# A change to a kernel

A Trainium2 kernel in Tile for eight cores. Each change is traced through the code before it is run; then its result is given, and at the end why.

## The inputs

From the reference program:

~~~python
kernel_name = 'mk_cond_seq_d2_seqx_r2_dd6e07'
~~~

The reference program's inputs, by name, type and shape, before any split over the cores:

~~~text
x: bfloat16 [8, 1024, 512]
cond_2048: bfloat16 [8, 1024]
mask_BxS_ff1: bfloat16 [8, 1024]
L0_cond_norm_w: bfloat16 [512]
L0_cond_norm_b: bfloat16 [512]
L0_cond_q_w: bfloat16 [512, 512]
L0_cond_q_b: bfloat16 [512]
L0_cond_k_w: bfloat16 [512, 512]
L0_cond_k_b: bfloat16 [512]
L0_cond_v_w: bfloat16 [512, 512]
L0_cond_v_b: bfloat16 [512]
L0_cond_emb_w: bfloat16 [1024, 1024]
L0_cond_emb_b: bfloat16 [1024]
L0_cond_sb_norm_w: bfloat16 [512]
L0_cond_sb_norm_b: bfloat16 [512]
L0_cond_out_w: bfloat16 [512, 512]
L0_cond_out_b: bfloat16 [512]
L1_cond_ln_g: bfloat16 [512]
L1_cond_ln_b: bfloat16 [512]
L1_cond_ada_w: bfloat16 [1536, 1024]
L1_cond_ada_b: bfloat16 [1536]
L1_cond_in_proj_w: bfloat16 [2048, 512]
L1_cond_conv_w: bfloat16 [1024, 4]
L1_cond_conv_b: bfloat16 [1024]
L1_cond_x_proj_w: bfloat16 [96, 1024]
L1_cond_dt_proj_w: bfloat16 [1024, 64]
L1_cond_dt_proj_b: bfloat16 [1024]
L1_cond_A_log: bfloat16 [1024, 16]
L1_cond_D_param: bfloat16 [1024]
L1_cond_out_proj_w: bfloat16 [512, 1024]
~~~

## The kernel

This version passes the check below. Parts that the changes do not touch are left out, as marked.

~~~python
import concourse.bass as bass
import concourse.tile as tile
from concourse import mybir
BF = mybir.dt.bfloat16
F32 = mybir.dt.float32
I32 = mybir.dt.int32
ALU = mybir.AluOpType
ACTF = mybir.ActivationFunctionType
AX = mybir.AxisListType
T = 1024
D = 512
# ... lines 12 to 25 stand in the diff
    ax = ("core_a", "core_b", "hbm")
    return {
        "x": (ax, None, None),
        "cond_2048": (ax, None),
        "mask_BxS_ff1": (ax, None),
    }
def kernel(tc, ins, outs):
    nc = tc.nc
    out_d = outs[0]
    V, S, G, PE, SY = nc.vector, nc.scalar, nc.gpsimd, nc.tensor, nc.sync
    from contextlib import ExitStack
    with ExitStack() as es:
        cp = es.enter_context(tc.sbuf_pool(name="const", bufs=1))
        at = es.enter_context(tc.sbuf_pool(name="attn", bufs=2))
        pS = es.enter_context(tc.tile_pool(name="pS", bufs=2, space=bass.MemoryType.PSUM))
        pB = es.enter_context(tc.tile_pool(name="pB", bufs=2, space=bass.MemoryType.PSUM))
        pY = es.enter_context(tc.tile_pool(name="pY", bufs=1, space=bass.MemoryType.PSUM))
        pG = es.enter_context(tc.tile_pool(name="pG", bufs=2, space=bass.MemoryType.PSUM))
        dr = es.enter_context(tc.tile_pool(name="dram", bufs=2, space=bass.MemoryType.DRAM))
# ... lines 45 to 59 left out
        su = su_cm.__enter__()
        wk = su
        xs = su.tile([128, 8, D], BF, name="xs", bufs=1)
        x_r = ins["x"].rearrange("b (s p) d -> (b p) s d", p=128)
# ... lines 64 to 66 left out
        def ld_rows(grp, items, eng):
            r0 = 0
            for k, n in items:
                rows[k] = (grp, r0, n)
                if k in ("cond_2048", "mask_BxS_ff1"):
                    eng.dma_start(out=vrow[r0:r0 + n, grp, :], in_=ins[k].rearrange("b (r c) -> (b r) c", c=128))
                elif k in ("L0_cond_q_b", "L0_cond_k_b"):
                    eng.dma_start(out=vrow[r0:r0 + 5, grp, 0:96], in_=ins[k][0:480].rearrange("(r c) -> r c", c=96))
                    eng.dma_start(out=vrow[r0 + 5:r0 + 6, grp, 0:32], in_=ins[k][480:512].rearrange("(r c) -> r c", c=32))
                else:
                    eng.dma_start(out=vrow[r0:r0 + n, grp, :], in_=ins[k].rearrange("(r c) -> r c", c=128))
                r0 += n
            return r0
        NR = [ld_rows(0, [("L0_cond_norm_w", 4), ("L0_cond_norm_b", 4)], S)]
        for s in range(4):
            SY.dma_start(out=xs[:, 2 * s:2 * s + 2, :], in_=x_r[:, 2 * s:2 * s + 2, :])
        NR.append(ld_rows(1, [("L0_cond_k_b", 6), ("L0_cond_q_b", 6), ("mask_BxS_ff1", 8)], G))
        wk_ = su.tile([128, 4, D], BF, name="wk_", bufs=1)
        S.dma_start(out=wk_[:], in_=ins["L0_cond_k_w"].rearrange("(k p) e -> p k e", p=128))
        wq_ = su.tile([128, 4, D], BF, name="wq_", bufs=1)
        S.dma_start(out=wq_[:], in_=ins["L0_cond_q_w"].rearrange("(k p) e -> p k e", p=128))
        wv = su.tile([128, 4, D], BF, name="wv", bufs=1)
        SY.dma_start(out=wv[:], in_=ins["L0_cond_v_w"].rearrange("(k p) e -> p k e", p=128))
        mrow = su.tile([128, T], BF, name="mrow", bufs=1)
        SY.dma_start(out=mrow[:], in_=ins["mask_BxS_ff1"].rearrange("b t -> (b t)").partition_broadcast(128))
        ident = cp.tile([128, 128], BF, name="ident")
# ... lines 93 to 99 stand in the diff
        V.memset(vbrow[:], 0.0)
        SY.dma_start(out=vbrow[0:1, :], in_=ins["L0_cond_v_b"].rearrange("(o e) -> o e", o=1))
        NR.append(ld_rows(2, [("cond_2048", 8), ("L0_cond_sb_norm_w", 4), ("L0_cond_sb_norm_b", 4), ("L0_cond_emb_b", 8),
                          ("L1_cond_ln_g", 4), ("L1_cond_ln_b", 4), ("L1_cond_ada_b", 12), ("L1_cond_D_param", 8)], G))
        embw = su.tile([128, 8, DI], BF, name="embw", bufs=1)
        ew_r = ins["L0_cond_emb_w"].rearrange("(k p) e -> p k e", p=128)
        for c in range(2):
            SY.dma_start(out=embw[:, 4 * c:4 * c + 4, :], in_=ew_r[:, 4 * c:4 * c + 4, :])
        wo = cp.tile([128, 4, D], BF, name="wo")
        SY.dma_start(out=wo[:], in_=ins["L0_cond_out_w"].rearrange("(k p) e -> p k e", p=128))
        obrow = cp.tile([128, D], BF, name="obrow")
        V.memset(obrow[:], 0.0)
        SY.dma_start(out=obrow[0:1, :], in_=ins["L0_cond_out_b"].rearrange("(o e) -> o e", o=1))
        cbrow = cp.tile([128, DI], BF, name="cbrow")
        G.memset(cbrow[:], 0.0)
        SY.dma_start(out=cbrow[0:1, :], in_=ins["L1_cond_conv_b"].rearrange("(o e) -> o e", o=1))
        cw = cp.tile([128, 8, 4], BF, name="cw")
        SY.dma_start(out=cw[:], in_=ins["L1_cond_conv_w"].rearrange("(e p) k -> p e k", p=128))
        al = cp.tile([128, 8, N], BF, name="al")
        SY.dma_start(out=al[:], in_=ins["L1_cond_A_log"].rearrange("(e p) n -> p e n", p=128))
        cbc = su.tile([128, DI], BF, name="cbc", bufs=1)
# ... lines 121 to 127 stand in the diff
        G.memset(kT[96:97, :, :].rearrange("p h t -> p (h t)"), 1.0)
        G.memset(qz[:].rearrange("p h t -> p (h t)"), 0.0)
        G.memset(qz[96:98, :, :].rearrange("p h t -> p (h t)"), 1.0)
        czs = su.tile([16, T], BF, name="czs", bufs=1)
        V.memset(czs[:], 0.0)
        cz = dr.tile([16, T], BF, name="cz", tag="cz", bufs=1)
        SY.dma_start(out=cz[:], in_=czs[:])
        blk3 = su.tile([96, 3], BF, name="blk3", bufs=1)
# ... lines 136 to 141 stand in the diff
            t = at.tile([128, 8], F32, name=name + "_t", tag="rs_t")
            V.tensor_scalar(v[:, :n], var_ap, 1e-5, None, ALU.add)
            V.tensor_scalar(y[:, :n].bitcast(I32), v[:, :n].bitcast(I32), 1, None, ALU.arith_shift_right)
            V.tensor_scalar(y[:, :n].bitcast(I32), y[:, :n].bitcast(I32), -1.0, float(0x5F3759DF), ALU.mult, ALU.add)
            for _ in range(2):
                V.tensor_tensor(t[:, :n], y[:, :n], y[:, :n], ALU.mult)
                V.scalar_tensor_tensor(t[:, :n], t[:, :n], -0.5, v[:, :n], ALU.mult, ALU.mult)
                V.scalar_tensor_tensor(y[:, :n], t[:, :n], 1.5, y[:, :n], ALU.add, ALU.mult)
            return y
        ET = mybir.EngineType
        man = tc.manual_schedule(engines={ET.PE, ET.Activation, ET.DVE})
        man.__enter__()
        st = su.tile([128, 8, 6], F32, name="st0", bufs=1)
        mv0 = su.tile([128, 8, 2], F32, name="mv0", bufs=1)
        xh = su.tile([128, 8, D], BF, name="xh", bufs=1)
        xT = su.tile([128, 4, T], BF, name="xT", bufs=1)
        for c in range(2):
            for s in range(4 * c, 4 * c + 4):
                V.bn_stats(st[:, s, :], xs[:, s, :])
# ... lines 161 to 175 left out
        def x_tr(c):
            for k in range(4):
                pt = gen0([128, 4, 128], BF, "xTp")
# ... lines 179 to 181 left out
                src = pt[:].rearrange("p s t -> p (s t)")
# ... lines 183 to 187 left out
        def qk_proj(t, half):
            m = 96 if t < 5 else 32
            for w, o, which in ((wk_, kT, 0), (wq_, qT, 1)):
                ps = gen0([96, 512], F32, "qkp")
                for k in range(4):
                    PE.matmul(ps[0:m, :], w[:, k, 96 * t:96 * t + m], xT[:, k, 512 * half:512 * half + 512],
                              start=(k == 0), stop=(k == 3))
                dst = o[0:m, t, 512 * half:512 * half + 512]
                if which == 0:
                    S.activation(dst, ps[0:m, :], ACTF.Identity, bias=kb[0:m, t:t + 1])
                else:
                    V.tensor_scalar(dst, ps[0:m, :], qb[0:m, t:t + 1], None, ALU.add)
        va = cp.tile([128, 8, H, 33], BF, name="va")
        def v_proj(s):
            ps = gen0([128, 512], F32, "vp")
            for k in range(4):
                PE.matmul(ps[:], xT[:, k, 128 * s:128 * s + 128], wv[:, k, :], start=(k == 0), stop=False)
            PE.matmul(ps[:], sel[:, 0:128], vbrow[:], start=False, stop=True)
            src = ps[:].rearrange("p (h c) -> p h c", c=32)
            if s % 2 == 0:
                V.tensor_scalar(va[:, s, :, 0:32], src, mv_[:, s:s + 1], None, ALU.mult)
            else:
                S.activation(va[:, s, :, 0:32], src, ACTF.Copy, scale=mv_[:, s:s + 1])
            G.tensor_copy(va[:, s, :, 32:33], mw[:, s:s + 1].unsqueeze(2).broadcast_to((128, H, 1)))
        sqp = pY.tile([128, 2, 6, 8, 3], F32, name="sqp", tag="yps")
# ... lines 213 to 219 stand in the diff
                    S.activation(sq[:], o[0:96, t, :], ACTF.Square)
        def norms(t):
            for w in range(2):
                for s in range(8):
                    PE.matmul(sqp[:, w, t, s, :], sqs[t, w][:, 128 * s:128 * s + 128], blk3[:],
                              start=(t == 0 and w == 0 and s == 0), stop=True, skip_group_check=True)
        vec_group(0, S)
# ... lines 227 to 237 left out
        mmax = cp.tile([128, 1], F32, name="mmax")
# ... lines 239 to 269 left out
        def affine(name, wv_, bv_, sc, sh, half):
# ... lines 271 to 276 left out
            V.tensor_tensor(b[:], b[:], sh, ALU.add)
# ... lines 278 to 281 left out
        cwf = cp.tile([128, 8, 4], F32, name="cwf")
        V.tensor_scalar(cwf[:], cw[:], 0.5, None, ALU.mult)
        cdg = cp.tile([128, 8, 4, 128], BF, name="cdg")
        ddg = cp.tile([128, 8, 128], BF, name="ddg")
        dpar = vec("L1_cond_D_param")
        for e in range(8):
            for k in range(4):
                G.tensor_scalar(cdg[:, e, k, :], ident[:], cwf[:, e, k:k + 1], 1.0, ALU.mult, ALU.mult)
            G.tensor_scalar(ddg[:, e, :], ident[:], dpar[:, e:e + 1], 1.0, ALU.mult, ALU.mult)
        nA = cp.tile([128, 8, N], F32, name="nA")
        S.activation(nA[:], al[:], ACTF.Exp)
        V.tensor_scalar(nA[:], nA[:], -1.0, None, ALU.mult)
        hl = cp.tile([128, 8, N], F32, name="hl")
        halo = cp.tile([128, 8, 3], BF, name="halo")
# ... lines 296 to 343 stand in the diff
            mb = su.tile([1, T], F32, name="mb", bufs=1)
            V.tensor_scalar(mb[:], mrow[0:1, :], mmax[0:1, :], 1.0e6, ALU.subtract, ALU.mult)
            mbb = su.tile([1, T], BF, name="mbb", bufs=1)
            V.tensor_copy(mbb[:], mb[:])
            for t in range(6):
                SY.dma_start(out=kT[97:98, t, :], in_=mbb[:])
            V.memset(mw[:], 1.0)
            V.tensor_copy(mv_[:], vec("mask_BxS_ff1"))
# ... lines 352 to 361 stand in the diff
                            sp = gen([128, 512], F32, "smx")
# ... lines 363 to 369 stand in the diff
                ct = gen([16, 128], BF, "ctp")
                PE.transpose(ct[:], cmb[:, s, :], ident[:])
# ... lines 372 to 387 stand in the diff
        wdt = cp.tile([128, 8, 128], BF, name="wdt")
        wop = cp.tile([128, 8, D], BF, name="wop")
        adv = cp.tile([128, 12], F32, name="adv")
        ctb = su.tile([128, DI], BF, name="ctb", bufs=1)
        def p_cond():
            V.tensor_scalar(chalf[:], vec("cond_2048"), 0.5, None, ALU.mult)
            S.activation(cth[:], chalf[:], ACTF.Tanh)
            V.scalar_tensor_tensor(cb_[:], cth[:], 1.0, chalf[:], ALU.add, ALU.mult)
            S.activation(ctb[:], cbc[:], ACTF.Tanh, scale=0.5)
            V.scalar_tensor_tensor(ctb[:], ctb[:], 1.0, cbc[:], ALU.add, ALU.mult)
        def p_emb():
            eps_ = gen([128, 8], F32, "embps")
            for e in range(8):
                for k in range(8):
                    PE.matmul(eps_[:, e:e + 1], embw[:, k, 128 * e:128 * e + 128], cb_[:, k:k + 1],
                              start=(k == 0), stop=(k == 7))
            V.tensor_tensor(ev[:], eps_[:], vec("L0_cond_emb_b"), ALU.add)
# ... lines 405 to 419 left out
        def p_small():
            nt = su.tile([96, DI], BF, name="xpn", bufs=1)
            SY.dma_start(out=nt[:], in_=ins["L1_cond_x_proj_w"][:, :])
            pt = gen([128, 8, 96], BF, "wtp2")
# ... lines 424 to 430 left out
            pt = gen([128, 8, 128], BF, "wtp3")
# ... lines 432 to 435 left out
        def p_wop(j):
# ... lines 437 to 439 left out
            pt = gen([128, 8, 128], BF, "wtp4")
# ... lines 441 to 443 left out
        prep = [p_cond, p_emb]
        prep += [lambda c=c, j=j: p_ada(c, j) for c in range(6) for j in range(2)]
        prep += [lambda e=e: p_wip(e) for e in range(16)]
        prep += [p_small]
        prep += [lambda j=j: p_wop(j) for j in range(4)]
        def attn_run(i, rate):
# ... lines 450 to 452 left out
            while todo or live:
                for g in list(live):
                    try:
                        next(g)
                    except StopIteration:
                        live.remove(g)
                acc += rate() if callable(rate) else rate
                while todo and acc >= 1.0:
                    acc -= 1.0
                    g = attn_unit(*todo.pop(0))
                    next(g)
                    live.append(g)
                yield
        done = k = 0
# ... lines 467 to 473 stand in the diff
        while done < len(prep):
            prep[done]()
            done += 1
        s0a, s0b = s0["ab"]
        s1a, s1b = s0["ab1"]
# ... lines 479 to 493 stand in the diff
            live = list(gens)
            while live:
                for g in list(live):
                    try:
                        next(g)
                    except StopIteration:
                        live.remove(g)
                if live:
                    yield
        def staggered(gens, gap):
            todo, live, n = list(gens), [], 0
            while todo or live:
                for g in list(live):
                    try:
                        next(g)
                    except StopIteration:
                        live.remove(g)
                if todo and n % gap == 0:
                    g = todo.pop(0)
                    try:
                        next(g)
                        live.append(g)
                    except StopIteration:
                        pass
                n += 1
                if todo or live:
                    yield
# ... lines 521 to 544 stand in the diff
                V.scalar_tensor_tensor(hT[:, k, :], th[:], 1.0, xh_[:], ALU.add, ALU.mult)
            yield from staggered([l0t(k) for k in range(4)], 1)
            yield
            def l0b(s):
                ps = genf([128, D], F32, "ops")
                for k in range(4):
                    PE.matmul(ps[:], hT[:, k, 128 * s:128 * s + 128], wo[:, k, :], start=(k == 0), stop=False)
# ... lines 552 to 643 stand in the diff
                yield
                S.activation(df, df, ACTF.Exp)
                yield
                S.activation(df, df, ACTF.Ln, bias=1.0)
                yield
# ... lines 649 to 762 stand in the diff
                else:
                    ps = gen([128, D], F32, "fps")
                    for e in range(8):
                        PE.matmul(ps[:], b["yz"][:, e, 128 * s:128 * s + 128], wop[:, e, :], start=(e == 0), stop=(e == 7))
                yield
# ... lines 768 to 774 stand in the diff
                    with tc.collective(replica_groups=[list(range(8))], shared_outs=[every[:]], sems=1) as cc:
# ... lines 776 to 782 stand in the diff
                        yield
        def chain(*gens):
            for g in gens:
                yield from g
                yield
        def idle(n):
            for _ in range(n):
                yield
        rate_now = [R0]
        def attn_all():
# ... lines 793 to 801 stand in the diff
                        next(g)
# ... lines 803 to 835 stand in the diff
~~~

## The check

Each version is built for the chip and then run in the instruction-level simulator with its race detector on. The run must end, and the outputs must be finite and agree with the reference within bounds. A version can fail by a data race, a semaphore race, a deadlock, NaN or inf, wrong values, a read of memory that it has not written, or a refusal by the build. The simulator fills memory that was never written with NaN and refuses most reads of bytes that still belong to an earlier tile. Tile gives a tile its slot at its first write; tiles of one tag take their slots in the order in which the code first writes them, while other ready work may be reordered; a deadlock over slots is found when the kernel is built.

## Change 1, to the kernel above

~~~diff
--- before.py
+++ after.py
@@ -12,14 +12,14 @@
 H = 16
 DI = 1024
 N = 16
-TB = 256
-NB = T // TB
-NS = TB // 128
-NG = 4
+BLOCKS = [128, 256, 256, 256, 128]
+OFFS = [sum(BLOCKS[:i]) for i in range(len(BLOCKS))]
+NB = len(BLOCKS)
+TBM = 256
 SAFE = 3600.0
 BIG = 1.0e36
 DA_LEAD = 3
-R0, R1, R2 = 1.2, 2.0, 1.1
+R0, R1, R2 = 1.2, 1.6, 1.1
 CB = 5
 EV = 2
 def input_shard_spec():
@@ -93,7 +93,7 @@
         V.memset(ident[:], 1.0)
         G.affine_select(out=ident[:], in_=ident[:], pattern=[[1, 128]], base=0, channel_multiplier=-1,
                         compare_op=ALU.is_equal, fill=0.0)
-        sel = cp.tile([128, TB], BF, name="sel")
+        sel = cp.tile([128, TBM], BF, name="sel")
         V.memset(sel[:], 0.0)
         V.memset(sel[0:1, :], 1.0)
         vbrow = su.tile([128, D], BF, name="vbrow", bufs=1)
@@ -121,7 +121,7 @@
         SY.dma_start(out=cbc[:], in_=ins["cond_2048"].rearrange("b t -> (b t)").partition_broadcast(128))
         kT = cp.tile([98, 6, T], BF, name="kT")
         qT = cp.tile([96, 6, T], BF, name="qT")
-        qz = cp.tile([98, H, TB], BF, name="qz")
+        qz = cp.tile([98, H, TBM], BF, name="qz")
         V.memset(kT[0:96, 5, :], 0.0)
         V.memset(qT[0:96, 5, :], 0.0)
         G.memset(kT[96:98, :, :].rearrange("p h t -> p (h t)"), 0.0)
@@ -136,6 +136,12 @@
         V.memset(blk3[:], 0.0)
         for a in range(3):
             V.memset(blk3[32 * a:32 * a + 32, a:a + 1], 1.0)
+        ipns = []
+        for e in range(4):
+            ipn = su.tile([128, 4, D], BF, name="ipn", tag="ipn", bufs=4)
+            SY.dma_start(out=ipn[:], in_=ins["L1_cond_in_proj_w"][512 * e:512 * e + 512, :].rearrange(
+                "(j p) d -> p j d", p=128))
+            ipns.append(ipn)
         def rstd_of(var_ap, n, name):
             v = at.tile([128, 8], F32, name=name + "_v", tag="rs_v")
             y = at.tile([128, 8], F32, name=name + "_y", tag="rs_y", bufs=4)
@@ -213,7 +219,7 @@
         sqs = {}
         def squares(t):
             for w, o in ((0, qT), (1, kT)):
-                sq = sqs[t, w] = su.tile([96, T], BF, name="sq", tag="sq", bufs=4)
+                sq = sqs[t, w] = su.tile([96, T], BF, name="sq", tag="sq", bufs=3)
                 if w == 0:
                     V.tensor_tensor(sq[:], o[0:96, t, :], o[0:96, t, :], ALU.mult)
                 else:
@@ -296,48 +302,50 @@
         G.memset(halo[:], 0.0)
         ybuf = {}
         nt_of = (6, 5, 5)
-        def fill_q(t0):
+        def fill_q(t0, tb):
             for a in range(3):
-                V.tensor_copy(qz[32 * a:32 * a + 32, a:a + 3 * nt_of[a] - 2:3, :],
-                              qT[32 * a:32 * a + 32, 0:nt_of[a], t0:t0 + TB])
+                V.tensor_copy(qz[32 * a:32 * a + 32, a:a + 3 * nt_of[a] - 2:3, 0:tb],
+                              qT[32 * a:32 * a + 32, 0:nt_of[a], t0:t0 + tb])
+            SY.dma_start(out=qz[96:97, :, 0:tb], in_=cz[:, t0:t0 + tb].rearrange("(o h) t -> o h t", o=1))
         HG = 7
         def attn_prep(i):
-            ybuf[i] = at.tile([128, NS, D], BF, name=f"y{i}", tag="y", bufs=1)
-            fill_q(i * TB)
-            SY.dma_start(out=qz[96:97, :, :], in_=cz[:, i * TB:i * TB + TB].rearrange("(o h) t -> o h t", o=1))
+            ybuf[i] = at.tile([128, 2, D], BF, name=f"y{i}", tag="y", bufs=1)
+            fill_q(OFFS[i], BLOCKS[i])
         cur = {}
         def attn_unit(i, h, mg):
+            tb = BLOCKS[i]
+            ns, gm = tb // 128, 512 // tb
             hh = h % HG
             nh = min(HG, H - (h - hh))
             pool, tag = (pB, "b") if i == 0 and mg % 2 == 1 else (pS, "S")
-            sp = pool.tile([128, 2, TB], F32, name="sps", tag=tag)
-            for g in range(2):
-                m = 2 * mg + g
-                PE.matmul(sp[:, g, :], kT[:, h // 3, 128 * m:128 * m + 128], qz[:, h, :], start=True, stop=True)
-            yield
-            pe = at.tile([128, 2, TB], BF, name="pexp", tag="pexp", bufs=5)
+            sp = pool.tile([128, gm, tb], F32, name="sps", tag=tag)
+            for g in range(gm):
+                m = gm * mg + g
+                PE.matmul(sp[:, g, :], kT[:, h // 3, 128 * m:128 * m + 128], qz[:, h, 0:tb], start=True, stop=True)
+            yield
+            pe = at.tile([128, gm, tb], BF, name="pexp", tag="pexp", bufs=5)
             S.activation(pe[:], sp[:], ACTF.Exp)
             yield
             yield
             if hh == 0 and mg == 0:
-                cur["ps"] = pY.tile([128, NS, HG, 33], F32, name="yps", tag="yps")
+                cur["ps"] = pY.tile([128, ns, HG, 33], F32, name="yps", tag="yps")
             yp = cur["ps"]
-            for g in range(2):
-                m = 2 * mg + g
-                for s in range(NS):
+            for g in range(gm):
+                m = gm * mg + g
+                for s in range(ns):
                     PE.matmul(yp[:, s, hh, :], pe[:, g, 128 * s:128 * s + 128], va[:, m, h, :],
                               start=(hh == 0 and m == 0 and s == 0), stop=(m == 7), skip_group_check=True)
-            if hh == nh - 1 and mg == 3:
+            if hh == nh - 1 and mg == 8 // gm - 1:
                 h0 = h - hh
                 y = ybuf[i]
-                rd = at.tile([128, NS, HG], F32, name="rden", tag="rden")
+                rd = at.tile([128, ns, HG], F32, name="rden", tag="rden")
                 V.reciprocal(rd[:, :, 0:nh], yp[:, :, 0:nh, 32])
-                for s in range(NS):
+                for s in range(ns):
                     V.tensor_tensor(y[:, s, 32 * h0:32 * (h0 + nh)].rearrange("p (h c) -> p h c", c=32),
                                     yp[:, s, 0:nh, 0:32], rd[:, s, 0:nh].unsqueeze(2).broadcast_to((128, nh, 32)),
                                     ALU.mult)
         def attn_list(i):
-            return [(i, h, mg) for h in range(H) for mg in range(4)]
+            return [(i, h, mg) for h in range(H) for mg in range(BLOCKS[i] // 64)]
         man.__exit__(None, None, None)
         fv = nc.values_load(flagi[0:1, 0:1], min_val=0, max_val=1)
         with tc.If(fv > 0):
@@ -352,10 +360,9 @@
             for s in range(8):
                 v_proj(s)
             cm = su.tile([128, 8, 16], F32, name="cm", bufs=1)
-            for i in range(NB):
-                fill_q(i * TB)
-                SY.dma_start(out=qz[96:97, :, :], in_=cz[:, i * TB:i * TB + TB].rearrange("(o h) t -> o h t", o=1))
-                for s in range(NS):
+            for i in range(4):
+                fill_q(i * TBM, TBM)
+                for s in range(2):
                     for h in range(H):
                         m2 = su.tile([128, 2], F32, name="m2", tag="m2")
                         for half in range(2):
@@ -363,7 +370,7 @@
                             PE.matmul(sp[:], qz[:, h, 128 * s:128 * s + 128], kT[:, h // 3, 512 * half:512 * half + 512],
                                       start=True, stop=True)
                             V.reduce_max(m2[:, half:half + 1], sp[:], AX.X)
-                        V.tensor_tensor(cm[:, NS * i + s, h:h + 1], m2[:, 0:1], m2[:, 1:2], ALU.max)
+                        V.tensor_tensor(cm[:, 2 * i + s, h:h + 1], m2[:, 0:1], m2[:, 1:2], ALU.max)
             cmb = su.tile([128, 8, 16], BF, name="cmb", bufs=1)
             V.tensor_scalar(cmb[:], cm[:], -1.0, None, ALU.mult)
             for s in range(8):
@@ -372,16 +379,10 @@
                 V.tensor_copy(czs[:, 128 * s:128 * s + 128], ct[:])
             SY.dma_start(out=cz[:], in_=czs[:])
         wip = cp.tile([128, 4, 2 * DI], BF, name="wip")
-        ipns = {}
         def p_wip(e):
-            if e % 4 == 0:
-                ipn = su.tile([128, 4, D], BF, name="ipn", tag="ipn", bufs=3)
-                SY.dma_start(out=ipn[:], in_=ins["L1_cond_in_proj_w"][128 * e:128 * e + 512, :].rearrange(
-                    "(j p) d -> p j d", p=128))
-                ipns["t"] = ipn
             pt = gen([128, 4, 128], BF, "wtp")
             for k in range(4):
-                PE.transpose(pt[:, k, :], ipns["t"][:, e % 4, 128 * k:128 * k + 128], ident[:])
+                PE.transpose(pt[:, k, :], ipns[e // 4][:, e % 4, 128 * k:128 * k + 128], ident[:])
             dst = wip[:, :, 128 * e:128 * e + 128]
             V.tensor_scalar(dst, pt[:], 1.0 if e < 8 else 0.5, None, ALU.mult)
         wxp = cp.tile([128, 8, 96], BF, name="wxp")
@@ -467,7 +468,7 @@
         with tc.manual_schedule(engines={ET.PE, ET.Activation}):
             for _ in attn_run(0, 1):
                 k += 1
-                want = min(len(prep), len(prep) * k // 64)
+                want = min(len(prep), len(prep) * k // (16 * BLOCKS[0] // 64))
                 while done < want:
                     prep[done]()
                     done += 1
@@ -479,15 +480,15 @@
         B = {}
         su_cm.__exit__(None, None, None)
         wk = es.enter_context(tc.sbuf_pool(name="late", bufs=2, reuse_waits="tile"))
-        def layer_norm(src, name):
-            stt = wk.tile([128, NS, 6], F32, name="st", tag="st")
-            mv = wk.tile([128, NS, 2], F32, name="mv", tag="mv")
-            for s in range(NS):
+        def layer_norm(src, ns, name):
+            stt = wk.tile([128, 2, 6], F32, name="st", tag="st")
+            mv = wk.tile([128, 2, 2], F32, name="mv", tag="mv")
+            for s in range(ns):
                 V.bn_stats(stt[:, s, :], src[:, s, :])
                 V.bn_aggr(mv[:, s, :], stt[:, s, :])
-            rs = rstd_of(mv[:, :, 1], NS, name)
-            yn = wk.tile([128, NS, D], BF, name="yn", tag="yn", bufs=1)
-            for s in range(NS):
+            rs = rstd_of(mv[:, 0:ns, 1], ns, name)
+            yn = wk.tile([128, 2, D], BF, name="yn", tag="yn", bufs=1)
+            for s in range(ns):
                 V.tensor_scalar(yn[:, s, :], src[:, s, :], mv[:, s, 0:1], rs[:, s:s + 1], ALU.subtract, ALU.mult)
             return yn
         def together(gens):
@@ -521,24 +522,26 @@
         early = [True]
         def genf(shape, dt, name):
             return gen1(shape, dt, name) if early[0] else gen(shape, dt, name)
-        def tr4(src, k, name):
-            pt = genf([128, NS, 128], BF, name)
-            for s in range(NS):
+        def tr4(src, ns, k, name):
+            pt = genf([128, ns, 128], BF, name)
+            for s in range(ns):
                 PE.transpose(pt[:, s, :], src[:, s, 128 * k:128 * k + 128], ident[:])
             return pt[:].rearrange("p s t -> p (s t)")
         later = []
         def front(i):
+            tb = BLOCKS[i]
+            ns, gp, ng = tb // 128, 512 // tb, 1024 // tb
             b = B[i] = dict(u={}, z={})
-            x1 = b["x1"] = wk.tile([128, NS, D], BF, name="x1", tag="x1", bufs=3)
-            SY.dma_start(out=x1[:], in_=x_r[:, NS * i:NS * i + NS, :])
-            yn = layer_norm(ybuf[i], "lnb")
-            hT = wk.tile([128, 4, TB], BF, name="hT", tag="hT")
+            x1 = b["x1"] = wk.tile([128, 2, D], BF, name="x1", tag="x1", bufs=3)
+            SY.dma_start(out=x1[:, 0:ns, :], in_=x_r[:, OFFS[i] // 128:OFFS[i] // 128 + ns, :])
+            yn = layer_norm(ybuf[i], ns, "lnb")
+            hT = wk.tile([128, 4, tb], BF, name="hT", tag="hT")
             yield
             def l0t(k):
-                ptf = tr4(yn, k, "ynp")
-                yield
-                xh_ = wk.tile([128, TB], BF, name="xh_", tag="xh_")
-                th = wk.tile([128, TB], BF, name="th", tag="th")
+                ptf = tr4(yn, ns, k, "ynp")
+                yield
+                xh_ = wk.tile([128, tb], BF, name="xh_", tag="xh_")
+                th = wk.tile([128, tb], BF, name="th", tag="th")
                 S.activation(th[:], ptf, ACTF.Tanh, bias=s0b[:, k:k + 1], scale=s0a[:, k:k + 1])
                 V.tensor_scalar(xh_[:], ptf, s0a[:, k:k + 1], s0b[:, k:k + 1], ALU.mult, ALU.add)
                 yield
@@ -552,92 +555,92 @@
                 PE.matmul(ps[:], sel[:, 0:128], obrow[:], start=False, stop=True)
                 yield
                 V.tensor_tensor(x1[:, s, :], ps[:], x1[:, s, :], ALU.add)
-            yield from staggered([l0b(s) for s in range(NS)], 1)
-            xn = layer_norm(x1, "lnc")
-            xnT = wk.tile([128, 4, TB], BF, name="xnT", tag="hT")
+            yield from staggered([l0b(s) for s in range(ns)], 1)
+            xn = layer_norm(x1, ns, "lnc")
+            xnT = wk.tile([128, 4, tb], BF, name="xnT", tag="hT")
             yield
             def l1t(k):
-                ptf = tr4(xn, k, "xnp")
+                ptf = tr4(xn, ns, k, "xnp")
                 yield
                 S.activation(xnT[:, k, :], ptf, ACTF.Identity, bias=s1b[:, k:k + 1], scale=s1a[:, k:k + 1])
             yield from staggered([l1t(k) for k in range(4)], 1)
             yield
             def inproj(ps, e0):
-                for g in range(2):
+                for g in range(gp):
                     e = e0 + g
                     for k in range(4):
                         PE.matmul(ps[:, g, :], wip[:, k, 128 * e:128 * e + 128], xnT[:, k, :],
                                   start=(k == 0), stop=(k == 3))
             def inx(e0):
-                xin = wk.tile([128, 2, TB + 3], BF, name="xin", tag="xin")
-                ps = genf([128, 2, TB], F32, "ips")
+                xin = wk.tile([128, gp, tb + 3], BF, name="xin", tag="xin")
+                ps = genf([128, gp, tb], F32, "ips")
                 inproj(ps, e0)
-                G.tensor_copy(xin[:, :, 0:3], halo[:, e0:e0 + 2, :])
-                yield
-                S.copy(xin[:, :, 3:TB + 3], ps[:])
+                G.tensor_copy(xin[:, :, 0:3], halo[:, e0:e0 + gp, :])
+                yield
+                S.copy(xin[:, :, 3:tb + 3], ps[:])
                 yield
                 if i + 1 < NB:
-                    G.tensor_copy(halo[:, e0:e0 + 2, :], xin[:, :, TB:TB + 3])
-                pc = genf([128, 2, TB], F32, "cps")
-                for g in range(2):
+                    G.tensor_copy(halo[:, e0:e0 + gp, :], xin[:, :, tb:tb + 3])
+                pc = genf([128, gp, tb], F32, "cps")
+                for g in range(gp):
                     e = e0 + g
                     for k in range(4):
-                        PE.matmul(pc[:, g, :], cdg[:, e, k, :], xin[:, g, k:k + TB], start=(k == 0), stop=False)
-                    PE.matmul(pc[:, g, :], cbrow[:, 128 * e:128 * e + 128], sel[:], start=False, stop=True)
-                yield
-                th = wk.tile([128, 2, TB], BF, name="thu", tag="thu")
+                        PE.matmul(pc[:, g, :], cdg[:, e, k, :], xin[:, g, k:k + tb], start=(k == 0), stop=False)
+                    PE.matmul(pc[:, g, :], cbrow[:, 128 * e:128 * e + 128], sel[:, 0:tb], start=False, stop=True)
+                yield
+                th = wk.tile([128, gp, tb], BF, name="thu", tag="thu")
                 S.activation(th[:], pc[:], ACTF.Tanh)
                 yield
-                ut = wk.tile([128, 2, TB], BF, name="u", tag="u", bufs=6)
+                ut = wk.tile([128, gp, tb], BF, name="u", tag="u", bufs=6)
                 V.scalar_tensor_tensor(ut[:], th[:], 1.0, pc[:], ALU.add, ALU.mult)
-                for g in range(2):
+                for g in range(gp):
                     b["u"][e0 + g] = ut[:, g, :]
-            yield from staggered([inx(e) for e in range(0, 8, 2)], 3 if i else 2)
-            yield
-            ps = genf([96, TB], F32, "xdp")
+            yield from staggered([inx(e) for e in range(0, 8, gp)], 3 if i else 2)
+            yield
+            ps = genf([96, tb], F32, "xdp")
             for e in range(8):
                 PE.matmul(ps[:], wxp[:, e, :], b["u"][e], start=(e == 0), stop=(e == 7))
-            xd = wk.tile([128, TB], BF, name="xd", tag="xd")
+            xd = wk.tile([128, tb], BF, name="xd", tag="xd")
             G.memset(xd[96:128, :], 1.0)
             yield
             V.tensor_copy(xd[0:96, :], ps[:])
-            cd = dr.tile([16, TB], BF, name="cd", tag="cd", bufs=4)
+            cd = dr.tile([16, tb], BF, name="cd", tag="cd", bufs=4)
             SY.dma_start(out=cd[:], in_=xd[80:96, :])
             yield
             b["C"] = []
-            for g in range(N // NG):
-                Cb = wk.tile([128, NG, TB], BF, name="Cb", tag="Cb", bufs=CB)
+            for g in range(N // ng):
+                Cb = wk.tile([128, ng, tb], BF, name="Cb", tag="Cb", bufs=CB)
                 SY.dma_start(out=Cb[:].rearrange("p n t -> p (n t)"),
-                             in_=cd[NG * g:NG * g + NG, :].rearrange("n t -> (n t)").partition_broadcast(128))
+                             in_=cd[ng * g:ng * g + ng, :].rearrange("n t -> (n t)").partition_broadcast(128))
                 b["C"].append(Cb)
             def bdiag():
-                bp = genf([128, NS, 128], BF, "btp")
-                for s in range(NS):
+                bp = genf([128, ns, 128], BF, "btp")
+                for s in range(ns):
                     PE.transpose(bp[:, s, :], xd[:, 128 * s:128 * s + 128], ident[:])
                 yield
-                Bt = wk.tile([128, NS, 16], BF, name="Bt", tag="Bt")
+                Bt = wk.tile([128, ns, 16], BF, name="Bt", tag="Bt")
                 V.tensor_copy(Bt[:], bp[:, :, 64:80])
                 yield
                 b["dB"] = {}
-                for g in range(N // NG):
-                    for s in range(NS):
-                        dB = wk.tile([128, NG, 128], BF, name="dB", tag="dB", bufs=8 * NS)
-                        G.affine_select(out=dB[:], in_=Bt[:, s, NG * g:NG * g + NG].unsqueeze(2).broadcast_to((128, NG, 128)),
-                                        pattern=[[0, NG], [1, 128]], base=0, channel_multiplier=-1,
+                for g in range(4):
+                    for s in range(ns):
+                        dB = wk.tile([128, 4, 128], BF, name="dB", tag="dB", bufs=16)
+                        G.affine_select(out=dB[:], in_=Bt[:, s, 4 * g:4 * g + 4].unsqueeze(2).broadcast_to((128, 4, 128)),
+                                        pattern=[[0, 4], [1, 128]], base=0, channel_multiplier=-1,
                                         compare_op=ALU.is_equal, fill=0.0)
                         b["dB"][g, s] = dB
                         yield
             def dtchain():
-                zr = wk.tile([128, 8, TB], BF, name="zr", tag="zr", bufs=1)
+                zr = wk.tile([128, 8, tb], BF, name="zr", tag="zr", bufs=1)
                 def dtp(e0):
-                    ps = genf([128, 2, TB], F32, "dtp")
-                    for g in range(2):
+                    ps = genf([128, gp, tb], F32, "dtp")
+                    for g in range(gp):
                         PE.matmul(ps[:, g, :], wdt[:, e0 + g, :], xd[:], start=True, stop=True)
                     yield
-                    S.copy(zr[:, e0:e0 + 2, :], ps[:])
-                yield from staggered([dtp(e) for e in range(0, 8, 2)], 1)
-                yield
-                dt_ = b["dt"] = wk.tile([128, 8, TB], BF, name="dt_", tag="dt_")
+                    S.copy(zr[:, e0:e0 + gp, :], ps[:])
+                yield from staggered([dtp(e) for e in range(0, 8, gp)], 1)
+                yield
+                dt_ = b["dt"] = wk.tile([128, 8, tb], BF, name="dt_", tag="dt_")
                 zf = zr[:].rearrange("p e t -> p (e t)")
                 df = dt_[:].rearrange("p e t -> p (e t)")
                 V.tensor_scalar(df, zf, 40.0, None, ALU.min)
@@ -649,114 +652,118 @@
                 yield
                 V.tensor_tensor(df, df, zf, ALU.max)
                 yield
-                du = wk.tile([128, 8, TB], BF, name="du", tag="zr", bufs=1)
+                du = wk.tile([128, 8, tb], BF, name="du", tag="zr", bufs=1)
                 if i > 0:
                     a0 = b["a0"] = wk.tile([128, 8, N], F32, name="a0", tag="a0")
                     G.tensor_tensor(a0[:], nA[:], dt_[:, :, 0:1].broadcast_to((128, 8, N)), ALU.mult)
                 for e in range(8):
-                    (G if i else V).tensor_tensor(du[:, e, :], dt_[:, e, :], b["u"][e], ALU.mult)
+                    (G if i > 1 else V).tensor_tensor(du[:, e, :], dt_[:, e, :], b["u"][e], ALU.mult)
                     if e % 2 == 1 and i:
                         yield
                     if e == 1 and i > 0:
                         S.activation(a0[:], a0[:], ACTF.Exp)
                 G.memset(dt_[:, :, 0:1], BIG)
                 yield
-                b["dT"] = wk.tile([128, NS, DI], BF, name="dT", tag="dT")
+                b["dT"] = wk.tile([128, ns, DI], BF, name="dT", tag="dT")
                 def dtt(s):
                     pt = genf([128, 8, 128], BF, "dup")
                     for e in range(8):
                         PE.transpose(pt[:, e, :], du[:, e, 128 * s:128 * s + 128], ident[:])
                     yield
                     V.tensor_copy(b["dT"][:, s, :], pt[:].rearrange("p e t -> p (e t)"))
-                yield from staggered([dtt(s) for s in range(NS)], 1)
+                yield from staggered([dtt(s) for s in range(ns)], 1)
             def inz(e0):
-                ps = genf([128, 2, TB], F32, "zps")
+                ps = genf([128, gp, tb], F32, "zps")
                 inproj(ps, 8 + e0)
                 yield
-                th = wk.tile([128, 2, TB], BF, name="thz", tag="thu")
+                th = wk.tile([128, gp, tb], BF, name="thz", tag="thu")
                 S.activation(th[:], ps[:], ACTF.Tanh)
                 yield
-                zt = wk.tile([128, 2, TB], BF, name="z", tag="z", bufs=6)
+                zt = wk.tile([128, gp, tb], BF, name="z", tag="z", bufs=6)
                 V.scalar_tensor_tensor(zt[:], th[:], 1.0, ps[:], ALU.add, ALU.mult)
-                for g in range(2):
+                for g in range(gp):
                     b["z"][e0 + g] = zt[:, g, :]
             def zchain():
                 for _ in range(4):
                     yield
-                yield from staggered([inz(e) for e in range(0, 8, 2)], 3)
-            if i:
+                yield from staggered([inz(e) for e in range(0, 8, gp)], 3)
+            if i > 1:
                 yield from together([dtchain(), bdiag(), zchain()])
             else:
-                later.append(staggered([inz(e) for e in range(0, 8, 2)], 3))
+                later.append(staggered([inz(e) for e in range(0, 8, gp)], 3))
                 yield from together([dtchain(), bdiag()])
-        NP = 64
-        def where(p):
-            i, r = divmod(p, NP)
-            j, r = divmod(r, 8)
-            return i, j, r // 2, 2 * (r % 2)
+        STEPS = [(i, j, n0) for i in range(NB) for j in range(8) for n0 in range(0, N, 512 // BLOCKS[i])]
         st_ = {}
+        def geo(i):
+            return BLOCKS[i] // 128, 512 // BLOCKS[i], BLOCKS[i]
         def sc_c(i, j):
             if i > 0:
                 c = st_["c", i, j] = wk.tile([128, N], BF, name="c", tag="c", bufs=3)
                 G.tensor_tensor(c[:], B[i]["a0"][:, j, :], hl[:, j, :], ALU.mult)
         def sc_dA(p):
-            i, j, g, n0 = where(p)
-            dA = st_["dA", p] = wk.tile([128, 2, TB], F32, name="dA", tag="dA", bufs=DA_LEAD + 1)
-            for n in range(2):
-                nn = NG * g + n0 + n
-                S.activation(dA[:, n, :], B[i]["dt"][:, j, :], ACTF.Exp, scale=nA[:, j, nn:nn + 1])
+            i, j, n0 = STEPS[p]
+            ns, w, tb = geo(i)
+            dA = st_["dA", p] = wk.tile([128, w, tb], F32, name="dA", tag="dA", bufs=DA_LEAD + 1)
+            for n in range(w):
+                S.activation(dA[:, n, :], B[i]["dt"][:, j, :], ACTF.Exp, scale=nA[:, j, n0 + n:n0 + n + 1])
         def sc_b(p):
-            i, j, g, n0 = where(p)
-            bp = st_["b", p] = pB.tile([128, 2, TB], F32, name="bps", tag="b")
-            for s in range(NS):
-                for n in range(2):
-                    PE.matmul(bp[:, n, 128 * s:128 * s + 128], B[i]["dT"][:, s, 128 * j:128 * j + 128],
-                              B[i]["dB"][g, s][:, n0 + n, :], start=(s == 0 and n == 0), stop=(i == 0),
-                              skip_group_check=True)
+            i, j, n0 = STEPS[p]
+            ns, w, tb = geo(i)
+            bp = st_["b", p] = pB.tile([128, w, tb], F32, name="bps", tag="b")
+            for s in range(ns):
+                PE.matmul(bp[:, :, 128 * s:128 * s + 128], B[i]["dT"][:, s, 128 * j:128 * j + 128],
+                          B[i]["dB"][n0 // 4, s][:, n0 % 4:n0 % 4 + w, :], start=(s == 0), stop=(i == 0),
+                          skip_group_check=True)
             if i > 0:
-                nn = NG * g + n0
-                PE.matmul(bp[:, :, 0], ident[:], st_["c", i, j][:, nn:nn + 2], start=False, stop=True,
+                PE.matmul(bp[:, :, 0], ident[:], st_["c", i, j][:, n0:n0 + w], start=False, stop=True,
                           skip_group_check=True)
         def sc_scan(p):
-            i, j, g, n0 = where(p)
-            if n0 == 0:
-                st_["h", i, j, g] = wk.tile([128, NG, TB], BF, name="h", tag="h", bufs=5)
-            h = st_["h", i, j, g]
-            V.tensor_tensor_scan(h[:, n0:n0 + 2, :].rearrange("p n t -> p (n t)"),
+            i, j, n0 = STEPS[p]
+            ns, w, tb = geo(i)
+            ng = 2 * w
+            lo, r = n0 - n0 % ng, n0 % ng
+            if r == 0:
+                st_["h", i, j, lo] = wk.tile([128, ng, tb], BF, name="h", tag="h", bufs=5)
+            h = st_["h", i, j, lo]
+            V.tensor_tensor_scan(h[:, r:r + w, :].rearrange("p n t -> p (n t)"),
                                  st_.pop(("dA", p))[:].rearrange("p n t -> p (n t)"),
                                  st_.pop(("b", p))[:].rearrange("p n t -> p (n t)"), 0.0, ALU.mult, ALU.add)
-            if n0 == 2:
-                lo = NG * g
+            if r:
                 if i + 1 < NB:
-                    G.tensor_copy(hl[:, j, lo:lo + NG].unsqueeze(2), h[:, :, TB - 1:TB])
-                G.tensor_tensor(h[:], h[:], B[i]["C"][g][:], ALU.mult)
+                    G.tensor_copy(hl[:, j, lo:lo + ng].unsqueeze(2), h[:, :, tb - 1:tb])
+                G.tensor_tensor(h[:], h[:], B[i]["C"][lo // ng][:], ALU.mult)
         def sc_y(p):
-            i, j, g, n0 = where(p)
-            if n0 != 2:
+            i, j, n0 = STEPS[p]
+            ns, w, tb = geo(i)
+            ng = 2 * w
+            lo, r = n0 - n0 % ng, n0 % ng
+            if not r:
                 return
-            if g == 0:
-                st_["y"] = pY.tile([128, TB], F32, name="ysum", tag="ysum")
+            if lo == 0:
+                st_["y"] = pY.tile([128, tb], F32, name="ysum", tag="ysum")
                 PE.matmul(st_["y"][:], ddg[:, j, :], B[i]["u"][j], start=True, stop=False)
-            h = st_.pop(("h", i, j, g))
-            for n in range(NG):
-                PE.matmul(st_["y"][:], ident[:], h[:, n, :], start=False, stop=(NG * g + n == N - 1))
+            h = st_.pop(("h", i, j, lo))
+            for n in range(ng):
+                PE.matmul(st_["y"][:], ident[:], h[:, n, :], start=False, stop=(lo + n == N - 1))
         def sc_yz(p):
-            i, j, g, n0 = where(p)
-            if n0 != 2 or g != N // NG - 1:
+            i, j, n0 = STEPS[p]
+            ns, w, tb = geo(i)
+            if n0 + w < N:
                 return
             if j == 0:
-                B[i]["yz"] = wk.tile([128, 8, TB], BF, name="yz", tag="yz", bufs=1)
+                B[i]["yz"] = wk.tile([128, 8, tb], BF, name="yz", tag="yz", bufs=1)
             V.tensor_tensor(B[i]["yz"][:, j, :], st_["y"][:], B[i]["z"][j], ALU.mult)
             if i == NB - 1:
-                for s in range(NS):
+                for s in range(ns):
                     if j == 0:
                         st_["fps", s] = gen([128, D], F32, "fps")
                     PE.matmul(st_["fps", s][:], B[i]["yz"][:, j, 128 * s:128 * s + 128], wop[:, j, :],
                               start=(j == 0), stop=(j == 7))
         def outp(i):
             b = B[i]
+            ns = BLOCKS[i] // 128
             mines = []
-            for s in range(NS):
+            for s in range(ns):
                 mine = wk.tile([128, D], BF, name="mine", tag="mine")
                 if i == NB - 1:
                     ps = st_["fps", s]
@@ -768,7 +775,7 @@
                 V.tensor_tensor(mine[:], ps[:], b["x1"][:, s, :], ALU.add)
                 mines.append(mine)
             yield
-            for s in range(NS):
+            for s in range(ns):
                 for c in range(2):
                     every = wk.tile([128, 8, 256], BF, name="every", tag="every", bufs=EV)
                     mc = mines[s][:, 256 * c:256 * c + 256]
@@ -776,7 +783,7 @@
                         (recv,) = cc.sems
                         cc.remote_dma_broadcast_einops(every[:], mc, remote_sem=recv, repeat="R p f -> S p R f")
                         cc.wait_inc(recv, 16, acquire=[every[:]])
-                    t0 = TB * i + 128 * s
+                    t0 = OFFS[i] + 128 * s
                     o = out_d[:, t0:t0 + 128, 256 * c:256 * c + 256].rearrange("r p d -> p r d")
                     SY.dma_start(out=o, in_=every[:])
                     for _ in range(8 if i + 1 < NB else 0):
@@ -793,9 +800,15 @@
             for i in range(1, NB):
                 yield from attn_run(i, lambda: rate_now[0])
                 ready.append(i)
-        ready = []
+                rate_now[0] = R2
+        ready, okay = [], set()
         with tc.manual_schedule(engines={ET.PE, ET.Activation, ET.DVE, ET.Pool, ET.SP}):
             bgs = [attn_all()]
+            def whole(i):
+                yield from front(i)
+                okay.add(i)
+                bgs.extend(later)
+                later.clear()
             def advance():
                 for g in list(bgs):
                     try:
@@ -803,33 +816,36 @@
                     except StopIteration:
                         bgs.remove(g)
                 while ready:
-                    bgs.insert(0, front(ready.pop(0)))
-            for _ in front(0):
+                    bgs.insert(0, whole(ready.pop(0)))
+            for _ in whole(0):
                 advance()
             early[0] = False
-            bgs += later
-            total = NB * NP
-            for p in range(DA_LEAD):
-                sc_dA(p)
-            sc_b(0)
-            for p in range(total + 6):
-                i, r = divmod(p, NP)
-                rate_now[0] = R1 if p < 14 else R2
-                if r == 0 and 0 < p < total:
-                    bgs.append(chain(idle(6), outp(i - 1)))
-                if (p + 4) % 8 == 0 and p + 4 < total:
-                    sc_c((p + 4) // NP, (p + 4) % NP // 8)
-                if p + DA_LEAD < total:
-                    sc_dA(p + DA_LEAD)
-                if p + 1 < total:
-                    sc_b(p + 1)
-                if p < total:
-                    sc_scan(p)
-                if p - 3 >= 0 and p - 3 < total:
-                    sc_y(p - 3)
-                if p - 4 >= 0 and p - 4 < total:
-                    sc_yz(p - 4)
+            rate_now[0] = R1
+            total = len(STEPS)
+            first = {(i, j): p for p, (i, j, n0) in reversed(list(enumerate(STEPS)))}
+            cj = sorted(first, key=first.get)
+            pa = pb = pn = pc = tick = 0
+            due = []
+            while pn < total or due or bgs:
+                if pn < total and STEPS[pn][1:] == (0, 0) and STEPS[pn][0] > 0 and STEPS[pn][0] - 1 not in st_:
+                    st_[STEPS[pn][0] - 1] = True
+                    bgs.append(chain(idle(4), outp(STEPS[pn][0] - 1)))
+                while pc < len(cj) and first[cj[pc]] <= pn + 4 and cj[pc][0] in okay:
+                    sc_c(*cj[pc])
+                    pc += 1
+                while pa < total and pa <= pn + DA_LEAD and STEPS[pa][0] in okay:
+                    sc_dA(pa)
+                    pa += 1
+                while pb < min(total, pn + 2) and STEPS[pb][0] in okay:
+                    sc_b(pb)
+                    pb += 1
+                if pn < min(pa, pb):
+                    sc_scan(pn)
+                    due += [(tick + 3, sc_y, pn), (tick + 4, sc_yz, pn)]
+                    pn += 1
+                for d in [d for d in due if d[0] <= tick]:
+                    d[1](d[2])
+                    due.remove(d)
                 advance()
-            while bgs:
-                advance()
+                tick += 1
             run(outp(NB - 1))
~~~

### Trace

1. Hunks in order.
 - Constants: blocks 128, 256, 256, 256, 128 at offsets 0, 128, 384, 640, 896; `R1` 2.0 to 1.6.
 - `sel` and `qz` are sized by `TBM`.
 - `ipns`: four `ipn` tiles loaded early, bufs 3 to 4; tag `sq` bufs 4 to 3.
 - `fill_q` gains the `cz` DMA; `attn_unit` takes `gm`, `ns`, `tb`; `p_wip` loses its load; the `want` count changes.
 - `layer_norm`, `tr4`, `front`: widths `tb`, `gp`, `ng`; tags `u`, `z`, `Cb`, `dB`, `hT`, `x1`.
 - `STEPS`, `sc_*`: step width `w`; `sc_b` merges its matmuls over n.
 - `outp`, `attn_all`, `whole`, and a main loop gated by `okay`.

2. Attention shapes. For tb=128, `gm` is 4, `sps` is 4*128*4 = 2048 bytes, one bank, and mg runs over 0..1; m = 4*mg+g reaches 7, and the close is at `mg == 8 // gm - 1` = 1. For tb=256, gm=2, mg 0..3, close at 3. `yps` is 231 or 462 fp32, within a bank. `y` has one unwritten half for ns=1, but `layer_norm` loops over ns and `rstd_of` gets `mv[:, 0:ns, 1]`. That closes.

3. `qz` row 96 for a block: `fill_q` rewrites columns 0:tb and the DMA fills row 96 for the same columns; matmuls read `0:tb`. The recompute branch uses TBM four times, covering 1024. Closed.

4. `ipns`: 512*e for e=0..3 covers 2048 rows; `ipns[e // 4][:, e % 4, ...]` gives row block 128*e. Net SBUF growth in `su` is 4 KiB minus one 2 KiB `sq`. Closed.

5. Scan operands. For tb=128, w=4, n0 in 0,4,8,12; dB group n0//4, columns 0:4; output [128,4,128], 512 fp32. For tb=256, w=2, columns 0:2 or 2:4, N=256 per s. First matmul starts with s=0 and clears the bank; s=1 writes disjoint columns with clear bits; the carry column adds where bits are set. `Cb` index lo//ng: ng=8 gives 0,1; ng=4 gives 0..3. Closed.

6. The main loop now decouples scans from fronts, so trace order against slot release must be counted. One call of `advance()` is one tick, and at most one scan is issued per tick. All five engines are in `manual_schedule`, so each queue keeps trace order.

7. Front lengths. For a 256 block, yields before the `Cb` loads: 1, l0t 5, 1, l0b 2, 1, l1t 4, 1, inx 13 (starts at n=0,3,6,9, ends at 13), 1, 1, 1 = 31. Then `dtchain`: dtp 4, 1, five around min/exp/ln/max, four in the du loop, 1, dtt 2 = 17. So `okay` gains the block at segment 48. In block 4, `x1` is loaded in segment 0, and `l0b` reads it on Vector in segment 1+5+1+1 = 8.

8. Attention lengths at `R2` 1.1: 64 units are issued by iteration 59 (64.9) and drained by 62; 32 units by iteration 30 (33.0), drained by 33. Iteration 1 of the next block comes in the call after the one that ends the previous block (lines 450 to 452 are left out; taken as `attn_prep(i)`, a `yield` and the setup of `todo`, `live`, `acc`). Let S_i be the tick of front(i)'s first segment. S3 = S2+63, S2 = S1+63, S4 = S3+34.

9. Scan timing. Block 1 becomes okay at S1+48, so its 64 scans take ticks S1+49 to S1+112. Block 2 is okay at S2+48 = S1+111, so its scans begin at B2 = S1+113 = S2+50. Hence S3 = B2+13. Block 2's scan k comes no earlier than tick B2+k.

10. Tag `u`, six slots: tiles per block 2, 4, 4, 4, 2. Block 3's third tile, at S3+25 = B2+38, needs block 2's first tile, whose last use is j=1; that passed by about B2+16. Closed for block 3; block 4's come later.

11. Tag `Cb`, `CB = 5`: indices are block 0: 0,1; block 1: 2-5; block 2: 6-9; block 3: 10-13; block 4: 14,15. Question: do block 3's loads stall SP? They stand at S3+31 = B2+44. Tiles 6-9 are live and tile 10 takes the fifth slot, so 11, 12, 13 wait for 6, 7, 8. Each is read for every j by `G.tensor_tensor(h[:], h[:], B[i]["C"][lo // ng][:], ALU.mult)`, last at j=7, after scans 57, 59 and 61. So SP stops until scan 61 has run. An SP stall alone is harmless if nothing behind it is needed sooner.

12. What is behind it? front(4) starts at S4 = S3+34, three ticks after those loads, and issues `SY.dma_start(out=x1[:, 0:ns, :], ...)` on the same SP queue. It cannot start before the waiting `Cb` DMAs ahead of it. Its reader is `V.tensor_tensor(x1[:, s, :], ps[:], x1[:, s, :], ALU.add)` at S4+8 = S3+42 = B2+55. Within that tick scan 55 at most precedes it; scans 56 to 63 come later in Vector's order.

13. Cycle: Vector's add waits for the `x1` DMA; the DMA sits behind Cb 11-13 on SP; those wait for GpSimd's multiplies after scans 57, 59 and 61; those scans sit on Vector behind the add. All five engines are in `manual_schedule`, so neither queue can step over. Margins: three ticks on SP, two to six on Vector.

14. Was the old spacing different? All blocks had 64 units, so fronts lay about 63 ticks apart and no front's `x1` load came right behind the previous front's stalled `Cb` loads. The short last block, 32 units, is what brings front(4) in before block 2's scans finish. This answers why five `Cb` slots passed before.

15. For block 2's own loads: at S2+31 = B2-19, SP waits for block 1's j=7, at most until B2-2. The `cz` DMA of attention 3 was issued before S2, and front(3)'s `x1` comes at B2+13. No cycle there.

16. Weighing: no data or value fault was found in the geometry. The cycle in step 13 follows from program order alone and holds on every schedule, so a slot deadlock found at the build is forecast. The residual doubt is the tick count with three setup lines left out.

Verdict before the run: it deadlocks (chance of passing: 9 in 100).

### Result

The version deadlocked.

~~~text
concourse.bass_interp.DeadlockException: Deadlock detected!
Tile Cb_7833 (needed by I-7834, InstDMACopy from kernel.py::613) is waiting for a slot of tag 'Cb' (without tag= or offset=, a tile's tag is its name) of pool 'late' (bufs=5); all of that tag's slots are held by Cb_5992, Cb_5994, Cb_5996, Cb_5998, Cb_7831.
Tile dA_8162 (needed by I-8163, InstActivation from kernel.py::708) is waiting for a slot of tag 'dA' (without tag= or offset=, a tile's tag is its name) of pool 'late' (bufs=4); all of that tag's slots are held by dA_8059, dA_8075, dA_8108, dA_8143.
If the tiles on a line above must be live at the same time, raise bufs= for their tag or give some of them another tag.
Core 0, ins I-7836, InstDMACopy from kernel.py::613 deadlocked waiting for instruction I-7834, InstDMACopy from kernel.py::613 to start in instruction I-7836
Core 0, ins I-7838, InstDMACopy from kernel.py::613 deadlocked waiting for instruction I-7836, InstDMACopy from kernel.py::613 to start in instruction I-7838
Core 0, ins I-7903, InstDMACopy from kernel.py::536 deadlocked waiting for instruction I-7838, InstDMACopy from kernel.py::613 to start in instruction I-7903
Core 0, ins I-8118, InstTensorTensor from kernel.py::557 deadlocked waiting for instruction I-7903, InstDMACopy from kernel.py::536 to complete in instruction I-8118
Core 0, ins I-8121, InstBNStats from kernel.py::487 deadlocked waiting for instruction I-7903, InstDMACopy from kernel.py::536 to complete in instruction I-8121
Core 0, ins I-8121, InstBNStats from kernel.py::487 deadlocked waiting for instruction I-8118, InstTensorTensor from kernel.py::557 to complete in instruction I-8121
Core 0, ins I-8122, InstBNStatsAggregate from kernel.py::488 deadlocked waiting for instruction I-8121, InstBNStats from kernel.py::487 to complete in instruction I-8122
[cut]
~~~

## Trying a fix

Steps 11 to 13 found it: I-7834, the load of `Cb_7833`, and I-7836 and I-7838 hold SP before I-7903, the `x1` load (line 536); I-8118 (line 557) waits on Vector before the releasing scans. `while ready:` starts the short block's front too early, so gate it on `okay`.

~~~diff
--- before.py
+++ after.py
@@ -816,5 +816,5 @@
                     except StopIteration:
                         bgs.remove(g)
-                while ready:
+                while ready and ready[0] - 1 in okay:
                     bgs.insert(0, whole(ready.pop(0)))
             for _ in whole(0):
~~~

front(4) moves from B2+47 to B2+62; its `x1` add then follows scan 61's multiply. The gate also keeps `xnT` of block 4 behind block 3's `inz` matmuls. No space is added. The risk is the last `Cb` load, near B3+20: it stalls SP behind two of outp(2)'s four stores, whose `every` slots outp(3) needs only later. Six ticks of margin, resting on left-out setup lines. Chance of passing: 75 in 100.

The patched version passed the check.

The run confirms that `ready[0] - 1 in okay` cures the deadlock at the build; the patched version was not run on a chip. The gate gives up the overlap of front(4) with the end of front(3). The `Cb` loads still wait on SP for multiplies traced later, so the cure rests on spacing; they are the other place to mend.

## Why change 1 failed

The rule comes from the message: a tile waits until its tag has a free slot, and in an ordered queue everything behind its first write waits too. That is fatal once the release waits, directly or through other engines' queues, for something queued behind that first write.

The passing kernel also loaded four `Cb` tiles for each 256-wide block into five slots, but every block had 64 attention units, so the next front's `x1` load came about 32 ticks after the `Cb` loads rather than three. That figure is a count from the code and was not measured.

On a chip. The build stops while the instructions are being ordered, so no program exists and nothing reaches a chip.

The trace in hindsight. Steps 8 and 9 and 11 to 13 decided it, and the cycle they give holds.

The counts agree on recount: 31 segments before the loads, 17 after, 63 and 34 attention ticks, scan 55 at the add.

Step 8 rested on the left-out lines 450 to 452. The first result fits a spacing of two or three ticks: I-7838 and I-7903 are 65 ids apart, against 215 from I-7903 to I-8118 over eight ticks. In the patched version front(4) starts about 15 ticks later, by the same count, and the build ends; that fits the spacing but does not measure it. Step 14's account of the old spacing is not run.

To carry over. When blocks become unequal and fronts are spaced by their length, recount for each in-order queue whether an instruction that waits for a slot is now followed by one that the freeing of that slot depends on, directly or through the order of other engines' queues. Here it was a load whose reader stood on Vector ahead of the scans that the releasing multiplies needed.
